# A change to a kernel

A Trainium2 kernel in raw Bass. Each change is traced through the code before it is run; then its result is given, and at the end why.

## The inputs

From the reference program:

~~~python
kernel_name = 'mk_gnn_ffn_d1_gnn_r32_d85fd0'
~~~

The reference program's inputs, by name, type and shape:

~~~text
x: float32 [625, 512]
src: int32 [10625]
dst: int32 [10625]
edge_type_8: int32 [10625]
L0_gnn_W_self: float32 [512, 512]
L0_gnn_b_self: float32 [512]
L0_gnn_W_rel: float32 [16, 512, 512]
L0_gnn_b_rel: float32 [16, 512]
L0_ffn_router_w: float32 [16, 512]
L0_ffn_gate_w: float32 [16, 512, 1024]
L0_ffn_up_w: float32 [16, 512, 1024]
L0_ffn_down_w: float32 [16, 1024, 512]
~~~

## The kernel

This version passes the check below. Parts that the changes do not touch are left out, as marked.

~~~python
from contextlib import ExitStack
import concourse.bass as bass
from concourse import mybir
F32 = mybir.dt.float32
F32R = mybir.dt.float32r
F16 = mybir.dt.float16
I32 = mybir.dt.int32
U32 = mybir.dt.uint32
ALU = mybir.AluOpType
ACT = mybir.ActivationFunctionType
AX = mybir.AxisListType
P = 128
N, D = 625, 512
TP, T = 125, 5
KC = D // P
R = 8
E = 10625
EP, EC = 125, 85
WIN = 18
NW = 36
# ... lines 21 to 29 left out
NX, F = 16, 1024
SLOTS = T * P
FC = F // P
MAXOV = (2 * N - NX) // P
TILES = NX + MAXOV
# ... lines 35 to 41 stand in the diff
    with ctx:
        def sb(name, shape, dt, c=ctx):
            return c.enter_context(nc.sbuf_tensor(name, shape, dt))
        def ps(name, shape, dt, c):
            return c.enter_context(nc.psum_tensor(name, shape, dt))
        def sem(name):
            return ctx.enter_context(nc.semaphore(name))
# ... lines 49 to 51 left out
        ident = sb("ident", [P, P], F32)
        ident16 = sb("ident16", [P, P], F16)
        ones = sb("ones", [P, P], F32)
        x_sb = sb("x_sb", [TP, T, D], F32)
        agg_whole = sb("agg_whole", [P, T, D], F32)
        agg_sb = agg_whole[0:TP]
# ... lines 58 to 61 left out
        before = sb("before", [TP, TP], F16)
        ones16 = sb("ones16", [TP, TP], F16)
        slot_iota = sb("slot_iota", [TP, P], F16)
# ... lines 65 to 84 stand in the diff
        t_full, wt_hi, wt_lo = sem("t_full"), sem("wt_hi"), sem("wt_lo")
        a_ready, at_ready = sem("a_ready"), sem("at_ready")
        h_full, h_hi, h_lo = sem("h_full"), sem("h_hi"), sem("h_lo")
# ... lines 88 to 97 stand in the diff
        slots_full, slots_ready, list_ready = sem("slots_full"), sem("slots_ready"), sem("list_ready")
        loaded = {k: [sem(f"{k}{i}_loaded") for i in range(2)] for k in "gud"}
# ... lines 100 to 117 left out
        def normalize(dve, xs, xn, nth, prepare=None):
            v = nc.vector
            for t in range(T + 1):
                if t < T:
                    if prepare:
                        link("dve", dve, prepare(t))
                    link("dve", dve, v.bn_stats(stats[:, t], xs[:, t]))
                    link("dve", dve, v.bn_aggr(meanvar[:, t], stats[:, t]))
                    v.tensor_scalar(rstd[:, t:t + 1], meanvar[:, t, 1:2], LN_EPS, None, ALU.add).then_inc(var_ready, 1)
                if t > 0:
                    dve.wait_ge(root_ready, T * nth + t)
                    link("dve", dve, v.reciprocal(rstd[:, t - 1:t], rstd[:, t - 1:t]))
                    v.tensor_scalar(xn[:, t - 1], xs[:, t - 1], meanvar[:, t - 1, 0:1], rstd[:, t - 1:t],
                                    ALU.subtract, ALU.mult).then_inc(ln_ready, 1)
        def root(act, nth, t):
            act.wait_ge(var_ready, T * nth + t + 1)
            nc.scalar.activation(rstd[:, t:t + 1], rstd[:, t:t + 1], ACT.Sqrt).then_inc(root_ready, 1)
        with ExitStack() as g:
# ... lines 136 to 151 stand in the diff
                e_src = sb("e_src", [EP, EC], I32, f)
                e_dst = sb("e_dst", [EP, EC + 1], I32, f)
                e_type = sb("e_type", [EP, EC], I32, f)
# ... lines 155 to 161 left out
                win_f = sb("win_f", [EP, NW + 1], F32, f)
                counts = sb("counts", [EP, NW + 2], F32, f)
                crow = sb("crow", [1, NW + 2], F32, f)
# ... lines 165 to 174 stand in the diff
                    return p_t[:, t, 0:KC * TP].rearrange("p (c n) -> p c n", c=KC)
# ... lines 176 to 192 stand in the diff
                                 e_pack[:].rearrange("p c k -> p (c k)")).then_inc(edges_stored, 16)
# ... lines 194 to 196 left out
                    sp.dma_start(y_dram[NX * P:TILES * P, :].rearrange("(c p) d -> p c d", p=P),
                                 zero_rows[:].unsqueeze(1).to_broadcast([P, MAXOV, D])).then_inc(later_cleared, 16)
                    for i in range(2):
                        sp.dma_start(stage_gate[:, 2 * i:2 * i + 2], gate_w[0].rearrange("(c p) f -> p c f", p=P)[:, 2 * i:2 * i + 2]
# ... lines 201 to 208 stand in the diff
                    nc.gpsimd.iota(iota_i[:], [[1, PAIRS * KEYS]], base=0, channel_multiplier=0).then_inc(consts_ready, 1)
                    nc.gpsimd.memset(ones[:], 1.0).then_inc(consts_ready, 1)
                    pool.wait_ge(consts_ready, 3)
                    nc.gpsimd.affine_select(out=ident[:], in_=ones[:], compare_op=ALU.is_equal, fill=0.0, base=0,
# ... lines 213 to 220 stand in the diff
                    nc.gpsimd.iota(token_id_i[:], [[TP, T]], base=0, channel_multiplier=1)
                    link("pool", pool, nc.gpsimd.iota(expert_iota_i[:], [[1, NX]], base=0, channel_multiplier=0))
                    nc.gpsimd.tensor_copy(token_id[:], token_id_i[:])
                    nc.gpsimd.tensor_copy(expert_iota[:], expert_iota_i[:])
# ... lines 225 to 230 stand in the diff
                    dve.wait_ge(edge_loaded, 64)
                    dve.wait_ge(consts_ready, 2)
                    link("dve", dve, v.tensor_scalar(e_winf[:], e_dst[:, 0:EC], (WIN - 1) / 2, 1 / WIN, ALU.subtract, ALU.mult))
# ... lines 234 to 241 left out
                    v.tensor_copy(win_f[:], iota_i[0:EP, 0:NW + 1])
                    v.tensor_reduce(counts[:, NW + 1:NW + 2], below[:, 0, :], AX.X, ALU.add)
                    v.scalar_tensor_tensor(e_pack[:, :, 1], e_pair[:], -float(PAIR), e_src[:], ALU.mult, ALU.add)
# ... lines 245 to 255 stand in the diff
                    link("dve", dve, v.tensor_reduce(flags[:, 0:1], cdiff[:], AX.X, ALU.max))
                    link("dve", dve, v.tensor_scalar(flags[:, 1:2], flags[:, 0:1], float(CAP), None, ALU.is_gt))
                    link("dve", dve, v.tensor_tensor(flags[:, 2:3], flags[:, 1:2], crow[:, NW + 1:NW + 2], ALU.add))
# ... lines 259 to 289 stand in the diff
                src_hot = sb("src_hot", [P, 2, CH, PAIR], F16, f)
# ... lines 291 to 295 left out
                degree_t = sb("degree_t", [2 * R, N], F32, f)
                zero_row = sb("zero_row", [1, D], F32R, f)
# ... lines 298 to 304 stand in the diff
                    with nc.Block() as block:
# ... lines 306 to 336 stand in the diff
                            v.memset(zero_row[:].bitcast(F32), 0.0).then_inc(zero_ready, 1)
                            def window(q, k):
                                dve.wait_ge(win_loaded[k], 16 * q + 16)
                                if not (isinstance(q, int) and q == 0 and k < 2):
                                    dve.wait_ge(a_full, 4 * q + k - 1)
                                for c in range(CH):
                                    v.tensor_scalar(key_hot[:, k % 2, c], iota_row[:], win_key[:, bass.ds(4 * q + k, 1)],
                                                    win_edges[:, k, c, 0:1], ALU.add, ALU.is_equal)
# ... lines 345 to 371 stand in the diff
                            v.tensor_scalar(offs[:, 0:NW], offs[:, 0:NW], float(CAP), None, ALU.add)
                            def steps(r, last):
                                for n in range(2 * T):
# ... lines 375 to 383 stand in the diff
                            dve.wait_ge(deg_full, 1)
                            v.tensor_copy(degree_t[:, 0:4 * TP], p_tr[0:2 * R, 0:4 * TP])
                            v.tensor_copy(degree_t[:, 4 * TP:N], p_h[0:2 * R, 0, 0:TP]).then_inc(deg_copied, 1)
# ... lines 387 to 399 stand in the diff
                            def a_direct(r, st):
                                s.activation(lhs_a[:, st], a16[:, st, r, 0:N] if isinstance(r, int) else a16[:, st, bass.ds(r, 1), 0:N].rearrange("p a n -> p (a n)"),
                                             ACT.Copy, accum_out=degree[:, st, bass.ds(r, 1)]).then_inc(a_ready, 1)
                            def a_turned(r, dt, full):
                                act.wait_ge(t_full, full)
                                s.activation(lhs_at[:, dt].rearrange("p (t n) -> p t n", t=T), p_tr16[:, :, 0:TP], ACT.Copy,
                                             accum_out=degree[:, dt, bass.ds(r + R, 1)]).then_inc(at_ready, 1)
                            def store_counts(q, k):
                                act.wait_ge(a_full, 4 * q + k + 1)
                                for x in range(2):
                                    tiles = (T + 1 - x) // 2
                                    i = s.copy(a16[:, x::2, :, bass.ds((4 * q + k) * WIN, WIN)],
# ... lines 412 to 426 stand in the diff
                                    store_counts(q, k)
                            act.wait_ge(a_stored, NW)
# ... lines 429 to 449 stand in the diff
                            steps(R - 1, True)
# ... lines 451 to 460 stand in the diff
                                                    a16[:, st, bass.ds(r, 1), dt * TP:(dt + 1) * TP].rearrange("p a n -> p (a n)"),
                                                    ident16[0:TP, 0:TP])
                                i.then_inc(t_full, 1)
                            def split_product(o, slot, t, dc, start, stop):
                                at = slice(t * TP, (t + 1) * TP)
                                m.matmul(o, xt_hi[:, dc, at], wt_hi_sb[:, slot, dc], start=start, stop=False)
                                m.matmul(o, xt_hi[:, dc, at], wt_lo_sb[:, slot, dc], start=False, stop=False)
                                return m.matmul(o, xt_lo[:, dc, at], wt_hi_sb[:, slot, dc], start=False, stop=stop)
# ... lines 469 to 478 left out
                            def window(q, k):
                                pe.wait_ge(onehot_ready, 4 * q + k + 1)
                                if not (isinstance(q, int) and q == 0 and k < 2):
                                    pe.wait_ge(a_stored, 4 * q + k - 1)
                                for x in range(2):
                                    wide = (T + 1 - x) // 2 * KEYS
                                    for c in range(CH):
# ... lines 486 to 512 stand in the diff
                                    window(q, k)
                            pe.wait_ge(a_stored, NW)
                            pe.wait_ge(zero_ready, 1)
                            for t in range(T):
                                m.matmul(p_agg[0:TP, t], zero_row[:, 0:TP], zero_row[:], start=True, stop=False)
                            def steps(r, last):
# ... lines 519 to 542 stand in the diff
                                    else:
# ... lines 544 to 552 stand in the diff
                                steps(r, False)
                            steps(R - 1, True)
                            pe.wait_ge(at_ready, R * T)
                            pe.wait_ge(a_ready, R * T)
                            for t in range(T):
                                o = p_tr[0:2 * R, t * TP:(t + 1) * TP] if t < 4 else p_h[0:2 * R, 0, 0:TP]
                                i = m.transpose(o, degree[:, t], ident[0:TP, 0:TP])
# ... lines 560 to 566 stand in the diff
        with ExitStack() as g:
# ... lines 568 to 581 left out
            hs_lo = sb("hs_lo", [P, FC, P], F32R, g)
# ... lines 583 to 589 stand in the diff
            hot = sb("hot", [TP, 2, T, NX], F32, g)
# ... lines 591 to 618 left out
            def w_piece(k, e, i):
                w = w_dram[k][e] if isinstance(e, int) else w_dram[k][bass.ds(e, 1)].rearrange("a r f -> (a r) f")
                rows = w.shape[0] // 2
# ... lines 622 to 631 left out
            with ExitStack() as f:
                p_gate = ps("p_gate", [P, F], F32, f)
                p_up = ps("p_up", [P, F], F32, f)
                p_ht = ps("p_ht", [P, F], F32, f)
# ... lines 636 to 642 stand in the diff
                block = f.enter_context(nc.Block())
                @block.sync
                def _(sp):
# ... lines 646 to 697 left out
                    last = listed(n - 1)
                    for i in range(2):
                        sp.wait_ge(split_lo["g"], 2 * n - 1 + i)
                        sp.dma_start(as_down(half(stage["g"], "g", i)), w_piece("d", last, i)).then_inc(loaded["g"][i], 16)
                @block.gpsimd
                def _(pool):
                    q = nc.gpsimd
                    def gather(e, at):
                        q.tensor_copy(column[:], slot_token[:, bass.ds(at, 1)]).then_inc(column_copied, 1)
# ... lines 707 to 721 left out
                def _(dve):
# ... lines 723 to 730 stand in the diff
                        dve.wait_ge(split_hi[k], 2 * e + i + 1)
                        v.tensor_tensor(half(w_lo[k][:], k, i), staged(k, e, i), half(w_hi[k][:], k, i).bitcast(F32),
                                        ALU.subtract).then_inc(split_lo[k], 1)
                    def x_low(e):
                        dve.wait_ge(xt_hi_ready, e + 1)
                        v.tensor_tensor(xs_lo[:].rearrange("p c n -> p (c n)"), p_x[:], xs_hi[:].rearrange("p c n -> p (c n)").bitcast(F32),
                                        ALU.subtract).then_inc(xt_lo_ready, 1)
                    def hidden(e):
                        dve.wait_ge(done["u"], e + 1)
                        for i in range(2):
                            dve.wait_ge(silu_ready, 2 * e + i + 1)
                            v.tensor_tensor(hid[:, i * 512:(i + 1) * 512], silu[:, i * 512:(i + 1) * 512], p_up[:, i * 512:(i + 1) * 512],
                                            ALU.mult).then_inc(hid_ready, 1)
                    def h_low(e):
                        for i in range(2):
                            dve.wait_ge(ht_hi_ready, 2 * e + i + 1)
                            v.tensor_tensor(hs_lo[:, 4 * i:4 * i + 4].rearrange("p c n -> p (c n)"), p_ht[:, i * 512:(i + 1) * 512],
                                            hs_hi[:, 4 * i:4 * i + 4].rearrange("p c n -> p (c n)").bitcast(F32),
                                            ALU.subtract).then_inc(ht_lo_ready, 1)
# ... lines 750 to 765 left out
                    v.tensor_tensor(mask[:, 0:T], hot[:, 0], hot[:, 1], ALU.add).then_inc(mask_ready, 1)
                    v.tensor_tensor(gap[:], best[:, 1], best[:, 0], ALU.subtract).then_inc(gap_ready, 1)
# ... lines 768 to 821 left out
                    v.tensor_scalar(later_tiles[:], end[0:1, GROUPS - 1:GROUPS], float(NX), None, ALU.subtract).then_inc(list_ready, 1)
# ... lines 823 to 873 left out
                def _(act):
                    s = nc.scalar
                    def high(k, e, i, past=False):
# ... lines 877 to 882 left out
                        s.copy(half(w_hi[k][:], k, i), staged(k, e, i)).then_inc(split_hi[k], 1)
                    def x_high(e):
                        act.wait_ge(xt_full, e + 1)
                        s.copy(xs_hi[:].rearrange("p c n -> p (c n)"), p_x[:]).then_inc(xt_hi_ready, 1)
# ... lines 887 to 892 left out
                    def h_high(e):
                        for i in range(2):
                            act.wait_ge(ht_full, 2 * e + i + 1)
                            s.copy(hs_hi[:, 4 * i:4 * i + 4].rearrange("p c n -> p (c n)"), p_ht[:, i * 512:(i + 1) * 512]).then_inc(ht_hi_ready, 1)
                    def y_copy(e, first):
# ... lines 898 to 900 left out
                        s.copy(y_sb[:], p_y[:]).then_inc(y_copied, 1)
                        act.wait_ge(y_copied, e + 1)
                        act.dma_start(y_dram[bass.ds(e * P, P), :], y_sb[:]).then_inc(y_stored, 16)
                    def x2_copy(t):
                        act.wait_ge(x2_full, t + 1)
                        s.copy(xt2[:, t % 2].rearrange("p c n -> p (c n)"), p_t[t % 2]).then_inc(x2_copied, 1)
# ... lines 907 to 920 left out
                    s.copy(slot_token[:], p_slots).then_inc(slots_ready, 1)
# ... lines 922 to 961 left out
                    act.sem_inc(all_stored, 1)
# ... lines 963 to 972 stand in the diff
                            i = m.matmul(p_logits[:, t], xt2[:, t % 2, dc], router_t[:, dc], start=(dc == 0), stop=(dc == KC - 1))
# ... lines 974 to 1012 left out
                    def down(e, first, last=False):
                        key, at = ("g", e + 1) if last else ("d", e)
                        hi, lo = [as_down(w[key][:]) for w in (w_hi, w_lo)]
                        if not first:
                            pe.wait_ge(y_copied, e)
                        for c in range(FC):
                            if c % 4 == 0:
                                pe.wait_ge(ht_lo_ready, 2 * e + c // 4 + 1)
                                pe.wait_ge(split_lo[key], 2 * at + c // 4 + 1)
# ... lines 1022 to 1046 left out
            with ExitStack() as f:
                rows = [stage["g"].rearrange("p c f -> p (c f)")[0:TP, 0:T * D].rearrange("p (t d) -> p t d", t=T),
# ... lines 1049 to 1051 left out
                def _(pool):
                    for t in range(T):
                        for c, signal in enumerate((first_loaded, second_loaded)):
                            nc.gpsimd.indirect_dma_start(rows[c][:, t], None, y_dram,
                                                         bass.IndirectOffsetOnAxis(ap=y_at[:, c * T + t:c * T + t + 1].bitcast(U32), axis=0)
                                                         ).then_inc(signal[t], 16)
                @block.vector
                def _(dve):
                    v = nc.vector
                    for t in range(T):
# ... lines 1062 to 1064 left out
                        v.scalar_tensor_tensor(x_sb[:, t], rows[1][:, t], weight[:, 1, t:t + 1], x_sb[:, t], ALU.mult, ALU.add).then_inc(combined, 1)
                @block.sync
                def _(sp):
                    for t in range(T):
                        sp.wait_ge(combined, t + 1)
                        sp.dma_start(out[t * TP:(t + 1) * TP, :], x_sb[:, t]).then_inc(out_stored, 16)
                    sp.wait_ge(out_stored, 16 * T)
NAMES = ["x", "src", "dst", "edge_type_8", "L0_gnn_W_self", "L0_gnn_b_self", "L0_gnn_W_rel", "L0_gnn_b_rel",
         "L0_ffn_router_w", "L0_ffn_gate_w", "L0_ffn_up_w", "L0_ffn_down_w"]
def kernel(**inputs):
    import numpy as np
# ... lines 1076 to 1082 stand in the diff
    result = run_bass_kernel_spmd(nc, [arrays], core_ids=[0])
    return result.results[0]["out"]
~~~

## The check

Each version is built for the chip and then run in the instruction-level simulator with its race detector on. The run must end, and the outputs must be finite and agree with the reference within bounds. A version can fail by a data race, a semaphore race, a deadlock, NaN or inf, wrong values, a read of memory that it has not written, or a refusal by the build. The simulator fills memory that was never written with NaN and refuses most reads of bytes that still belong to an earlier tile.

## Change 1, to the kernel above

~~~diff
--- before.py
+++ after.py
@@ -35,7 +35,7 @@
 FIXED = 1
 AHEAD = 8
 GROUPS = NX + FIXED
-B_SELF = 32
+MAIN = 112
 LN_EPS = 1e-5
 def build(nc, x, src, dst, edge_type, w_self, b_self, w_rel, b_rel, router_w, gate_w, up_w, down_w, out):
     ctx = ExitStack()
@@ -65,20 +65,22 @@
         expert_iota = sb("expert_iota", [TP, NX], F32)
         tile_iota = sb("tile_iota", [1, TILES], F32)
         token_id = sb("token_id", [TP, T], F32)
-        router_sb = sb("router_sb", [NX, D], F32)
+        router_t = sb("router_t", [P, KC, NX], F32)
         chain = {e: sem(f"{e}_chain") for e in ("dve", "act", "pool")}
         consts_ready = sem("consts_ready")
         x_loaded = sem("x_loaded")
         edge_loaded = sem("edge_loaded")
         small_loaded = sem("small_loaded")
-        first_w_loaded = sem("first_w_loaded")
+        self_w_loaded, first_w_loaded = sem("self_w_loaded"), sem("first_w_loaded")
+        self_w_hi, self_w_lo, xt_ready = sem("self_w_hi"), sem("self_w_lo"), sem("xt_ready")
+        self_full, self_taken = sem("self_full"), sem("self_taken")
+        self_bias_loaded = sem("self_bias_loaded")
         edges_packed, edges_stored = sem("edges_packed"), sem("edges_stored")
         var_ready, root_ready, ln_ready = sem("var_ready"), sem("root_ready"), sem("ln_ready")
         tr_full, tr_hi, tr_lo = sem("tr_full"), sem("tr_hi"), sem("tr_lo")
         count_ready, count_full = sem("count_ready"), sem("count_full")
         zero_ready = sem("zero_ready")
         next_w_loaded = sem("next_w_loaded")
-        self_full, self_added = sem("self_full"), sem("self_added")
         win_loaded = [sem(f"win_loaded{i}") for i in range(4)]
         onehot_ready, a_full, a_stored = sem("onehot_ready"), sem("a_full"), sem("a_stored")
         wa_loaded, wb_loaded = sem("wa_loaded"), sem("wb_loaded")
@@ -88,10 +90,9 @@
         deg_full, deg_copied, agg_full = sem("deg_full"), sem("deg_copied"), sem("agg_full")
         agg_added = sem("agg_added")
         round_sems = range(zero_ready.num, agg_added.num + 1)
-        assert len(round_sems) == 25
+        assert len(round_sems) == 23
         route_consts = sem("route_consts")
         later_cleared = sem("later_cleared")
-        router_full, router_copied = sem("router_full"), sem("router_copied")
         x2_full, x2_copied, logits_full = sem("x2_full"), sem("x2_copied"), sem("logits_full")
         ln2_stored, gap_ready, exp_ready = sem("ln2_stored"), sem("gap_ready"), sem("exp_ready")
         mask_ready, rank_full, places_ready = sem("mask_ready"), sem("rank_full"), sem("places_ready")
@@ -136,16 +137,15 @@
             a16 = sb("a16", [TP, T, R, NPAD], F16, g)
             xt_hi = sb("xt_hi", [P, KC, N], F32R, g)
             xt_lo = sb("xt_lo", [P, KC, N], F32R, g)
-            w_nat = sb("w_nat", [P, 2, 4, D], F32, g)
+            w_nat = sb("w_nat", [P, 2, KC, D], F32, g)
             wt_hi_sb = sb("wt_hi_sb", [P, 2, KC, D], F32R, g)
             wt_lo_sb = sb("wt_lo_sb", [P, 2, KC, D], F32R, g)
             iota_row = sb("iota_row", [P, PAIRS * KEYS], F16, g)
             win_key = sb("win_key", [P, NW], F32, g)
             offs = sb("offs", [1, NW + 1], I32, g)
-            bias = sb("bias", [B_SELF + 1, D], F32, g)
-            first = sb("first", [P, 1], F32, g)
-            def load_first(sp, slot, signal):
-                sp.dma_start(w_nat[:, slot], (w_self if slot else w_rel[R]).rearrange("(c p) d -> p c d", p=P)).then_inc(signal, 16)
+            bias = sb("bias", [2 * R, D], F32, g)
+            def load_first(sp, signal):
+                sp.dma_start(w_nat[:, 0], w_rel[R].rearrange("(c p) o -> p c o", p=P)).then_inc(signal, 16)
             with ExitStack() as f:
                 xn = sb("xn", [TP, T, D], F32, f)
                 iota_i = sb("iota_i", [P, PAIRS * KEYS], I32, f)
@@ -165,10 +165,12 @@
                 cdiff = sb("cdiff", [1, NW], F32, f)
                 flags = sb("flags", [1, 4], F32, f)
                 zero_rows = sb("zero_rows", [P, D], F32, f)
+                bias_self = sb("bias_self", [1, D], F32, f)
                 token_id_i = sb("token_id_i", [TP, T], I32, f)
                 expert_iota_i = sb("expert_iota_i", [TP, NX], I32, f)
                 p_t = ps("p_t", [P, T, 512], F32, f)
                 p_count = ps("p_count", [P, 512], F32, f)
+                p_self = ps("p_self", [P, 2, 512], F32, f)
                 def token_columns(a, t):
                     return a[:, :, t * TP:(t + 1) * TP]
                 def turned(t):
@@ -176,17 +178,19 @@
                 block = f.enter_context(nc.Block())
                 @block.sync
                 def _(sp):
+                    rows = x.rearrange("(t p) d -> p t d", p=TP)
+                    sp.dma_start(x_sb[0:MAIN], rows[0:MAIN]).then_inc(x_loaded, 16)
+                    sp.dma_start(x_sb[MAIN:TP], rows[MAIN:TP]).then_inc(x_loaded, 16)
                     sp.dma_start(e_src[:], src.rearrange("(p c) -> p c", p=EP)).then_inc(edge_loaded, 16)
                     sp.dma_start(e_type[:], edge_type.rearrange("(p c) -> p c", p=EP)).then_inc(edge_loaded, 16)
                     sp.wait_ge(consts_ready, 1)
                     sp.dma_start(e_dst[0:EP - 1, :], bass.AP(dst.tensor, 0, [[EC, EP - 1], [1, EC + 1]])).then_inc(edge_loaded, 16)
                     sp.dma_start(e_dst[EP - 1:EP, 0:EC], dst[(EP - 1) * EC:E].rearrange("(a b) -> a b", a=1)).then_inc(edge_loaded, 16)
-                    sp.dma_start(x_sb[:], x.rearrange("(t p) d -> p t d", p=TP)).then_inc(x_loaded, 16)
-                    sp.dma_start(router_sb[:], router_w).then_inc(small_loaded, 16)
-                    sp.dma_start(bias[0:2 * R], b_rel).then_inc(small_loaded, 16)
-                    sp.dma_start(bias[B_SELF:B_SELF + 1], b_self.rearrange("(a d) -> a d", a=1)).then_inc(small_loaded, 16)
-                    load_first(sp, 1, first_w_loaded)
-                    load_first(sp, 0, first_w_loaded)
+                    sp.dma_start(w_nat[:, 1], w_self.rearrange("(c p) o -> p c o", p=P)).then_inc(self_w_loaded, 16)
+                    sp.dma_start(bias_self[:], b_self.rearrange("(a d) -> a d", a=1)).then_inc(self_bias_loaded, 16)
+                    load_first(sp, first_w_loaded)
+                    sp.dma_start(bias[:], b_rel).then_inc(small_loaded, 16)
+                    sp.dma_start(router_t[:], router_w.rearrange("(c p) e -> p c e", p=P)).then_inc(small_loaded, 16)
                     sp.wait_ge(edges_packed, 1)
                     sp.wait_ge(consts_ready, 5)
                     sp.dma_start(edges_dram[0:E, :].rearrange("(p c) k -> p (c k)", p=EP),
@@ -201,8 +205,8 @@
                                      ).then_inc(loaded["g"][i], 16)
                     sp.wait_ge(edges_stored, 32)
                     sp.wait_ge(later_cleared, 16)
-                    sp.wait_ge(small_loaded, 48)
-                    sp.wait_ge(first_w_loaded, 32)
+                    sp.wait_ge(small_loaded, 32)
+                    sp.wait_ge(first_w_loaded, 16)
                 @block.gpsimd
                 def _(pool):
                     nc.gpsimd.memset(e_dst[:], 1 << 20).then_inc(consts_ready, 1)
@@ -213,8 +217,6 @@
                                             pattern=[[-1, P]], channel_multiplier=1).then_inc(consts_ready, 1)
                     nc.gpsimd.memset(e_pad[:], -1.0).then_inc(consts_ready, 1)
                     nc.gpsimd.memset(zero_rows[:], 0.0).then_inc(route_consts, 1)
-                    nc.gpsimd.memset(agg_sb[:], 0.0)
-                    nc.gpsimd.memset(first[:], 1.0)
                     nc.gpsimd.affine_select(out=before[:], in_=ones[0:TP, 0:TP], compare_op=ALU.is_gt, fill=0.0, base=0,
                                             pattern=[[1, TP]], channel_multiplier=-1)
                     nc.gpsimd.tensor_copy(ones16[:], ones[0:TP, 0:TP])
@@ -225,6 +227,10 @@
                     pool.wait_ge(consts_ready, 5)
                     nc.gpsimd.tensor_copy(slot_iota[:], iota_i[0:TP, 0:P])
                     nc.gpsimd.tensor_copy(tile_iota[:], iota_i[0:1, 0:TILES])
+                    for dc in range(KC):
+                        pool.wait_ge(self_w_hi, dc + 1)
+                        nc.gpsimd.tensor_tensor(wt_lo_sb[:, 1, dc], w_nat[:, 1, dc], wt_hi_sb[:, 1, dc].bitcast(F32),
+                                                ALU.subtract).then_inc(self_w_lo, 1)
                 @block.vector
                 def _(dve):
                     v = nc.vector
@@ -245,11 +251,22 @@
                     link("dve", dve, v.scalar_tensor_tensor(e_key[:], e_type[:], float(WIN), e_in[:], ALU.mult, ALU.add))
                     link("dve", dve, v.scalar_tensor_tensor(e_key[:], e_pair[:], float(KEYS), e_key[:], ALU.mult, ALU.add))
                     v.scalar_tensor_tensor(e_pack[:, :, 0], e_winf[:], float(KEY), e_key[:], ALU.mult, ALU.add).then_inc(edges_packed, 1)
+                    dve.wait_ge(x_loaded, 32)
+                    normalize(dve, x_sb, xn, 0)
+                    def low_columns(t):
+                        dve.wait_ge(tr_hi, t + 1)
+                        v.tensor_tensor(token_columns(xt_lo, t), turned(t), token_columns(xt_hi, t).bitcast(F32),
+                                        ALU.subtract).then_inc(xt_ready, 1)
+                    def take_self(t):
+                        dve.wait_ge(self_full, t + 1)
+                        v.tensor_copy(agg_sb[:, t], p_self[0:TP, t % 2]).then_inc(self_taken, 1)
+                    for t in range(T):
+                        low_columns(t)
                     link("dve", dve, v.tensor_tensor(below[:], e_winf[:].unsqueeze(1).to_broadcast([EP, NW + 1, EC]),
                                                     win_f[:].unsqueeze(2).to_broadcast([EP, NW + 1, EC]), ALU.is_lt))
                     v.tensor_reduce(counts[:, 0:NW + 1], below[:], AX.X, ALU.add).then_inc(count_ready, 1)
-                    dve.wait_ge(x_loaded, 16)
-                    normalize(dve, x_sb, xn, 0)
+                    take_self(0)
+                    take_self(1)
                     dve.wait_ge(count_full, 1)
                     link("dve", dve, v.tensor_copy(crow[:], p_count[0:1, 0:NW + 2]))
                     link("dve", dve, v.tensor_tensor(cdiff[:], crow[:, 1:NW + 1], crow[:, 0:NW], ALU.subtract))
@@ -259,31 +276,50 @@
                     link("dve", dve, v.tensor_scalar(flags[:, 3:4], flags[:, 2:3], 0.0, None, ALU.is_equal))
                     v.tensor_scalar(offs[:, 0:NW], crow[:, 0:NW], flags[:, 3:4], None, ALU.mult)
                     v.tensor_scalar(offs[:, NW:NW + 1], flags[:, 3:4], float(1 - ROUNDS), float(ROUNDS), ALU.mult, ALU.add)
-                    for t in range(T):
-                        dve.wait_ge(tr_hi, t + 1)
-                        v.tensor_tensor(token_columns(xt_lo, t), turned(t), token_columns(xt_hi, t).bitcast(F32),
-                                        ALU.subtract)
+                    for t in range(2, T):
+                        take_self(t)
                 @block.scalar
                 def _(act):
                     s = nc.scalar
                     for t in range(T):
                         root(act, 0, t)
-                    act.wait_ge(consts_ready, 4)
-                    s.copy(ident16[:], ident[:])
+                    act.wait_ge(self_w_loaded, 16)
+                    for dc in range(KC):
+                        s.copy(wt_hi_sb[:, 1, dc], w_nat[:, 1, dc]).then_inc(self_w_hi, 1)
                     for t in range(T):
                         act.wait_ge(tr_full, t + 1)
                         s.copy(token_columns(xt_hi, t), turned(t)).then_inc(tr_hi, 1)
+                    act.wait_ge(consts_ready, 4)
+                    s.copy(ident16[:], ident[:])
                 @block.tensor
                 def _(pe):
                     m = nc.tensor
-                    pe.wait_ge(count_ready, 1)
                     pe.wait_ge(consts_ready, 4)
-                    m.matmul(p_count[0:1, 0:NW + 2], ones[0:EP, 0:1], counts[:], start=True, stop=True).then_inc(count_full, 1)
                     for t in range(T):
                         pe.wait_ge(ln_ready, t + 1)
                         for dc in range(KC):
                             i = m.transpose(p_t[:, t, dc * TP:(dc + 1) * TP], xn[:, t, dc * P:(dc + 1) * P], ident[0:TP, 0:TP])
                         i.then_inc(tr_full, 1)
+                    def self_product(t):
+                        if t >= 2:
+                            pe.wait_ge(self_taken, t - 1)
+                        o, at = p_self[0:TP, t % 2], slice(t * TP, (t + 1) * TP)
+                        m.matmul(o, ones[0:1, 0:TP], bias_self[:], start=True, stop=False)
+                        pe.wait_ge(xt_ready, t + 1)
+                        for dc in range(KC):
+                            m.matmul(o, xt_hi[:, dc, at], wt_hi_sb[:, 1, dc], start=False, stop=False)
+                            m.matmul(o, xt_lo[:, dc, at], wt_hi_sb[:, 1, dc], start=False, stop=False)
+                            if t == 0:
+                                pe.wait_ge(self_w_lo, dc + 1)
+                            i = m.matmul(o, xt_hi[:, dc, at], wt_lo_sb[:, 1, dc], start=False, stop=(dc == KC - 1))
+                        i.then_inc(self_full, 1)
+                    pe.wait_ge(self_bias_loaded, 16)
+                    self_product(0)
+                    self_product(1)
+                    pe.wait_ge(count_ready, 1)
+                    m.matmul(p_count[0:1, 0:NW + 2], ones[0:EP, 0:1], counts[:], start=True, stop=True).then_inc(count_full, 1)
+                    for t in range(2, T):
+                        self_product(t)
             with ExitStack() as f:
                 win_edges = sb("win_edges", [P, 4, CH, 2], F32, f)
                 key_hot = sb("key_hot", [P, 2, CH, PAIRS * KEYS], F16, f)
@@ -298,7 +334,6 @@
                 p_agg = ps("p_agg", [P, T, 512], F32, f)
                 p_h = ps("p_h", [P, 2, 512], F32, f)
                 p_tr = ps("p_tr", [P, 512], F32, f)
-                p_first = [p_tr[:], p_agg[:, 4], p_h[:, 1], p_h[:, 0]]
                 p_tr16 = p_tr[0:TP].bitcast(F16)[:, 0:T * (TP + 1)].rearrange("p (t n) -> p t n", t=T)
                 rounds = nc.values_load(offs[0:1, NW:NW + 1], min_val=1, max_val=ROUNDS)
                 with nc.Fori(0, rounds):
@@ -306,31 +341,28 @@
                         @block.sync
                         def _(sp):
                             def w_load(slot, m, signal):
-                                sp.dma_start(w_nat[:, slot], w_rel[m].rearrange("(c p) d -> p c d", p=P)
+                                sp.dma_start(w_nat[:, slot], w_rel[m].rearrange("(c p) o -> p c o", p=P)
                                              if isinstance(m, int) else
-                                             w_rel[bass.ds(m, 1)].rearrange("a (c p) d -> p (a c) d", p=P)).then_inc(signal, 16)
+                                             w_rel[bass.ds(m, 1)].rearrange("a (c p) o -> p (a c) o", p=P)).then_inc(signal, 16)
                             def window(q, k):
                                 at = sp.value_load(offs[0:1, bass.ds(4 * q + k, 1)], min_val=0, max_val=EDGES - CAP)
                                 sp.dma_start(win_edges[:, k], edges_dram[bass.ds(at, CAP), :].rearrange("(p c) k -> p c k", c=CH)
                                              ).then_inc(win_loaded[k], 16)
                             for k in range(4):
                                 window(0, k)
-                            sp.wait_ge(t_full, KC)
                             w_load(1, 0, wb_loaded)
                             with sp.Fori(1, NW // 4) as q:
                                 for k in range(4):
                                     sp.wait_ge(onehot_ready, 4 * q + k - 3)
                                     window(q, k)
                             with sp.Fori(0, R - 1) as r:
-                                sp.wait_ge(t_full, 13 * r + 8)
+                                sp.wait_ge(wt_lo, 8 * r + KC)
                                 w_load(0, r + R + 1, wa_loaded)
-                                sp.wait_ge(t_full, 13 * r + 15)
+                                sp.wait_ge(wt_lo, 8 * r + 2 * KC)
                                 w_load(1, r + 1, wb_loaded)
-                            sp.wait_ge(t_full, 13 * (R - 1) + 8)
-                            load_first(sp, 0, next_w_loaded)
-                            sp.wait_ge(t_full, 13 * (R - 1) + 15)
-                            load_first(sp, 1, next_w_loaded)
-                            sp.wait_ge(next_w_loaded, 32)
+                            sp.wait_ge(wt_lo, 8 * (R - 1) + KC)
+                            load_first(sp, next_w_loaded)
+                            sp.wait_ge(next_w_loaded, 16)
                         @block.vector
                         def _(dve):
                             v = nc.vector
@@ -345,27 +377,18 @@
                                 for c in range(CH):
                                     i = v.tensor_scalar(src_hot[:, k % 2, c], iota_row[:, 0:PAIR], win_edges[:, k, c, 1:2], None, ALU.is_equal)
                                 i.then_inc(onehot_ready, 1)
-                            def w_low(slot, dc, hi, bank=p_tr[:]):
+                            def w_low(slot, dc, hi):
                                 dve.wait_ge(wt_hi, hi)
-                                v.tensor_tensor(wt_lo_sb[:, slot, dc], bank, wt_hi_sb[:, slot, dc].bitcast(F32),
+                                v.tensor_tensor(wt_lo_sb[:, slot, dc], w_nat[:, slot, dc], wt_hi_sb[:, slot, dc].bitcast(F32),
                                                 ALU.subtract).then_inc(wt_lo, 1)
                             def h_low(n, hi):
                                 dve.wait_ge(h_hi, hi)
                                 v.tensor_tensor(h_lo_sb[:, n % 2], p_h[0:TP, n % 2], h_hi_sb[:, n % 2].bitcast(F32),
                                                 ALU.subtract).then_inc(h_lo, 1)
-                            for dc in range(KC):
-                                w_low(1, dc, dc + 1, p_first[dc])
-                            for q in range(T + 1):
-                                for k in range(4):
-                                    window(q, k)
-                                    if q > 0 and k == 1:
-                                        dve.wait_ge(self_full, q)
-                                        v.scalar_tensor_tensor(agg_sb[:, q - 1], p_h[0:TP, (q - 1) % 2], first[0:TP], agg_sb[:, q - 1],
-                                                               ALU.mult, ALU.add).then_inc(self_added, 1)
-                                    if q == T and k >= 2:
-                                        for dc in (2 * k - 4, 2 * k - 3):
-                                            w_low(0, dc, KC + dc + 1, p_first[dc])
-                            with dve.Fori(T + 1, NW // 4) as q:
+                            for k in range(4):
+                                window(0, k)
+                                w_low(0, k, k + 1)
+                            with dve.Fori(1, NW // 4) as q:
                                 for k in range(4):
                                     window(q, k)
                             h_low(0, 1)
@@ -375,9 +398,9 @@
                                     if n < 2 * T - 1 or not last:
                                         h_low(n + 1, 10 * r + n + 2)
                                     if n < KC:
-                                        w_low(1, n, 8 * r + 8 + n + 1)
+                                        w_low(1, n, 8 * r + KC + n + 1)
                                     if n >= T and n < T + KC and not last:
-                                        w_low(0, n - T, 8 * r + 12 + n - T + 1)
+                                        w_low(0, n - T, 8 * r + 2 * KC + n - T + 1)
                             with dve.Fori(0, R - 1) as r:
                                 steps(r, False)
                             steps(R - 1, True)
@@ -387,13 +410,11 @@
                             for t in range(T):
                                 dve.wait_ge(agg_full, t + 1)
                                 v.tensor_tensor(agg_sb[:, t], agg_sb[:, t], p_agg[0:TP, t], ALU.add).then_inc(agg_added, 1)
-                            v.memset(first[:], 0.0)
                         @block.scalar
                         def _(act):
                             s = nc.scalar
-                            def w_high(slot, dc, full, bank=p_tr[:]):
-                                act.wait_ge(t_full, full)
-                                s.copy(wt_hi_sb[:, slot, dc], bank).then_inc(wt_hi, 1)
+                            def w_high(slot, dc):
+                                s.copy(wt_hi_sb[:, slot, dc], w_nat[:, slot, dc]).then_inc(wt_hi, 1)
                             def h_high(n, full):
                                 act.wait_ge(h_full, full)
                                 s.copy(h_hi_sb[:, n % 2], p_h[0:TP, n % 2]).then_inc(h_hi, 1)
@@ -412,15 +433,10 @@
                                                p_agg[0:TP, 2 * (k % 2) + x, 0:tiles * KEYS].rearrange("p (t r d) -> p t r d", t=tiles, r=R))
                                 i.then_inc(a_stored, 1)
                             for dc in range(KC):
-                                w_high(1, dc, dc + 1, p_first[dc])
-                            with act.Fori(0, T) as q:
+                                w_high(0, dc)
+                            with act.Fori(0, T + 1) as q:
                                 for k in range(4):
                                     store_counts(q, k)
-                            for k in range(4):
-                                store_counts(T, k)
-                                if k < 2:
-                                    for dc in (2 * k, 2 * k + 1):
-                                        w_high(0, dc, KC + dc + 1, p_first[dc])
                             h_high(0, 1)
                             with act.Fori(T + 1, NW // 4) as q:
                                 for k in range(4):
@@ -429,21 +445,20 @@
                             for st in range(T):
                                 a_direct(0, st)
                             def steps(r, last):
-                                base = 13 * r + 8
-                                g = 0
                                 for n in range(2 * T):
                                     if n < 2 * T - 1 or not last:
                                         h_high(n + 1, 10 * r + n + 2)
                                     if n < KC:
-                                        g += 1
-                                        w_high(1, n, base + g)
+                                        if n == 0:
+                                            act.wait_ge(wb_loaded, 16 * r + 16)
+                                        w_high(1, n)
                                     if n < T:
-                                        g += 1
-                                        a_turned(r, n, base + g)
+                                        a_turned(r, n, T * r + n + 1)
                                     if n >= T and not last:
                                         if n < T + KC:
-                                            g += 1
-                                            w_high(0, n - T, base + g)
+                                            if n == T:
+                                                act.wait_ge(wa_loaded, 16 * r + 16)
+                                            w_high(0, n - T)
                                         a_direct(r + 1, n - T)
                             with act.Fori(0, R - 1) as r:
                                 steps(r, False)
@@ -451,10 +466,6 @@
                         @block.tensor
                         def _(pe):
                             m = nc.tensor
-                            def w_turn(slot, dc, bank=p_tr[:]):
-                                for oc in range(4):
-                                    i = m.transpose(bank[:, oc * P:(oc + 1) * P], w_nat[:, slot, oc, dc * P:(dc + 1) * P], ident[:])
-                                i.then_inc(t_full, 1)
                             def a_turn(r, dt):
                                 for st in range(T):
                                     i = m.transpose(p_tr16[:, st, 0:TP],
@@ -486,27 +497,12 @@
                                         i = m.matmul(p_agg[0:TP, 2 * (k % 2) + x, 0:wide], src_hot[:, k % 2, c, x * TP:(x + 1) * TP],
                                                      key_hot[:, k % 2, c, 0:wide], start=(c == 0), stop=(c == CH - 1))
                                 i.then_inc(a_full, 1)
-                            for dc in range(KC):
-                                w_turn(1, dc, p_first[dc])
-                            for t in range(T):
-                                if t >= 2:
-                                    pe.wait_ge(self_added, t - 1)
-                                if t == 0:
-                                    pe.wait_ge(wt_lo, KC)
-                                m.matmul(p_h[0:TP, t % 2], ones[B_SELF:B_SELF + 1, 0:TP], bias[B_SELF:B_SELF + 1], start=True, stop=False)
+                            for k in range(4):
+                                window(0, k)
+                            with pe.Fori(1, T + 1) as q:
                                 for k in range(4):
-                                    i = split_product(p_h[0:TP, t % 2], 1, t, k, start=False, stop=(k == KC - 1))
-                                    if k == KC - 1:
-                                        i.then_inc(self_full, 1)
-                                    window(t, k)
-                            for k in range(4):
-                                window(T, k)
-                                if k == 1:
-                                    pe.wait_ge(self_added, T)
-                                if k < 2:
-                                    w_turn(0, 2 * k, p_first[2 * k])
-                                    w_turn(0, 2 * k + 1, p_first[2 * k + 1])
-                            pe.wait_ge(wt_lo, 2 * KC)
+                                    window(q, k)
+                            pe.wait_ge(wt_lo, KC)
                             h_product(0)
                             with pe.Fori(T + 1, NW // 4) as q:
                                 for k in range(4):
@@ -519,24 +515,10 @@
                                 for n in range(2 * T):
                                     if n < 2 * T - 1 or not last:
                                         if n + 1 == T:
-                                            pe.wait_ge(wt_lo, 8 * r + 12)
+                                            pe.wait_ge(wt_lo, 8 * r + 2 * KC)
                                         if n + 1 == 2 * T:
-                                            pe.wait_ge(wt_lo, 8 * r + 16)
+                                            pe.wait_ge(wt_lo, 8 * r + 3 * KC)
                                         h_product((n + 1) % (2 * T))
-                                    if n < KC:
-                                        if n == 0:
-                                            pe.wait_ge(wb_loaded, 16 * r + 16)
-                                            pe.wait_ge(wt_lo, 8 * r + 8)
-                                        else:
-                                            pe.wait_ge(at_ready, 5 * r + n)
-                                        w_turn(1, n)
-                                    if T <= n < T + KC and not last:
-                                        if n == T:
-                                            pe.wait_ge(wa_loaded, 16 * r + 16)
-                                            pe.wait_ge(at_ready, 5 * r + T)
-                                        else:
-                                            pe.wait_ge(wt_lo, 8 * r + 12 + n - T)
-                                        w_turn(0, n - T)
                                     pe.wait_ge(h_lo, 10 * r + n + 1)
                                     if n < T:
                                         pe.wait_ge(a_ready, 5 * r + n + 1)
@@ -544,9 +526,7 @@
                                         pe.wait_ge(at_ready, 5 * r + n - T + 1)
                                     add_messages(n)
                                     if n < T:
-                                        if n < KC:
-                                            pe.wait_ge(wt_lo, 8 * r + 8 + n + 1)
-                                        else:
+                                        if n:
                                             pe.wait_ge(at_ready, 5 * r + n)
                                         a_turn(r, n)
                             with pe.Fori(0, R - 1) as r:
@@ -560,7 +540,7 @@
                             i.then_inc(deg_full, 1)
                             pe.wait_ge(deg_copied, 1)
                             for t in range(T):
-                                m.matmul(p_agg[0:TP, t], degree_t[:, t * TP:(t + 1) * TP], bias[0:2 * R],
+                                m.matmul(p_agg[0:TP, t], degree_t[:, t * TP:(t + 1) * TP], bias[:],
                                          start=False, stop=True).then_inc(agg_full, 1)
                     nc.all_engine_barrier(sems_to_clear=round_sems)
         w_dram = {"g": gate_w, "u": up_w, "d": down_w}
@@ -583,7 +563,6 @@
             y_sb = sb("y_sb", [P, D], F32, g)
             ahead = [a.rearrange("p (c f) -> p c f", f=F)
                      for a in (agg_whole[:].rearrange("p t d -> p (t d)")[:, 0:2 * F], gate_ahead[:])]
-            router_t = sb("router_t", [P, KC, NX], F32, g)
             logits = sb("logits", [TP, T, NX], F32, g)
             rest = sb("rest", [TP, T, NX], F32, g)
             cand = sb("cand", [TP, T, NX], F32, g)
@@ -636,7 +615,6 @@
                 p_x = ps("p_x", [P, 512], F32, f)
                 p_y = ps("p_y", [P, 512], F32, f)
                 p_t = [p_gate[:, 0:KC * TP], p_gate[:, 512:512 + KC * TP]]
-                p_router = p_y[:, 0:KC * NX].rearrange("p (c e) -> p c e", c=KC)
                 p_logits = p_up[0:TP, 0:T * NX].rearrange("p (t e) -> p t e", t=T)
                 p_rank = p_ht[0:TP, 0:(T + 1) * NX].rearrange("p (t e) -> p t e", t=T + 1)
                 p_slots = p_up[:, 512:512 + T * NX]
@@ -723,8 +701,6 @@
                     v = nc.vector
                     def add_relu(t):
                         return v.scalar_tensor_tensor(x_sb[:, t], agg_sb[:, t], 0.0, x_sb[:, t], ALU.max, ALU.add)
-                    dve.wait_ge(router_full, 1)
-                    v.tensor_copy(router_t[:], p_router).then_inc(router_copied, 1)
                     v.memset(mask[:, T], 0.0)
                     normalize(dve, x_sb, xn2, 1, add_relu)
                     def low(k, e, i):
@@ -963,10 +939,6 @@
                 @block.tensor
                 def _(pe):
                     m = nc.tensor
-                    for dc in range(KC):
-                        i = m.transpose(p_router[:, dc], router_sb[:, dc * P:(dc + 1) * P], ident[0:NX, 0:NX])
-                    i.then_inc(router_full, 1)
-                    pe.wait_ge(router_copied, 1)
                     def token_logits(t):
                         pe.wait_ge(x2_copied, t + 1)
                         for dc in range(KC):
@@ -1076,7 +1048,8 @@
     from concourse import bacc
     from concourse.bass_utils import run_bass_kernel_spmd
     nc = bacc.Bacc("TRN2", target_bir_lowering=False, num_devices=1)
-    arrays = {f"in_{n}": np.ascontiguousarray(inputs[n]) for n in NAMES}
+    turned = {"L0_gnn_W_self": (1, 0), "L0_gnn_W_rel": (0, 2, 1), "L0_ffn_router_w": (1, 0)}
+    arrays = {f"in_{n}": np.ascontiguousarray(np.transpose(inputs[n], turned[n]) if n in turned else inputs[n]) for n in NAMES}
     args = [nc.dram_tensor(n, a.shape, mybir.dt.from_np(a.dtype), kind="ExternalInput").ap() for n, a in arrays.items()]
     out = nc.dram_tensor("out", (N, D), F32, kind="ExternalOutput").ap()
     build(nc, *args, out)
~~~

### Trace

1. Hunks in order.
- `B_SELF` goes and `MAIN = 112` comes.
- `router_sb` is replaced by an outer `router_t`. New semaphores are `self_w_loaded`, `self_w_hi`, `self_w_lo`, `xt_ready`, `self_taken` and `self_bias_loaded`. `self_full` moves and `self_added` goes.
- The round-semaphore assert drops to 23, and the router semaphores go.
- `w_nat` holds weights already transposed. `bias` shrinks to 2R rows and `first` goes. `bias_self` and `p_self` (2 banks) arrive.
- First block: SP load order, Pool low halves, DVE order and `take_self`, ACT high halves, PE self products.
- Round block: `p_first`, `w_turn` and the self work go, and the counts of `t_full`, `wt_hi` and `wt_lo` change.
- Tail: router transposes go, and the host transposes three inputs.

2. Layout. The old code turned `w_nat[:, slot, oc, dc*P:...]` into rows d and columns o. The host now gives `W_self` as (d, o) and `W_rel` as (m, d, o). `"(c p) o -> p c o"` therefore puts d = 128c+p on partition p, and `wt_hi_sb[:, slot, dc]` receives [128, 512] over o. The router input becomes (512, 16), and `"(c p) e -> p c e"` gives the [P, 4, 16] that the matmul over `router_t[:, dc]` reads. The values match the old ones.

3. PSUM and SBUF. First block: `p_t` 5 banks, `p_count` 1, `p_self` 2, total 8. The round block takes 5+2+1 = 8, so nothing outer is held. In SBUF the first block loses `router_sb` (2048 B) and `first`, and gains `bias_self` (2048 B) and `router_t` (256 B). The growth is about a quarter KiB, and the left-out sizes prevent a total.

4. Assert. From `zero_ready` to `agg_added`: 2, then 4 `win_loaded` (6), then 3 (9), `wa`/`wb` (11), `t_full`/`wt_hi`/`wt_lo` (14), `a_ready`/`at_ready` (16), three h (19), three deg/agg (22), `agg_added` (23). The count holds.

5. SP loads. Two x DMAs share `x_loaded`, but DVE waits for the full 32. `edge_loaded` still gets 64. `small_loaded` gets 32 and `first_w_loaded` 16, both awaited at the block's end. `bias_self` has its own semaphore, awaited by PE.

6. Could PE read `wt_hi_sb[:, 1]` before ACT writes it, since PE never waits on `self_w_hi`? PE waits `xt_ready >= t+1`. DVE raises that after `tr_hi >= t+1`, and ACT raises that on a copy issued after all four weight copies. The Trainium skill's PSUM page gives ScalarE and VectorE queues as strict FIFO, so the chain covers the high halves. `self_w_lo >= dc+1` guards each low half at t = 0, and later t follow in PE order.

7. Pool. `nc.gpsimd.tensor_tensor(wt_lo_sb[:, 1, dc], w_nat..., wt_hi_sb...bitcast(F32), ALU.subtract)` has only SBUF operands. The GPSIMD page's ban concerns PSUM. Its reads follow `self_w_hi`, which follows `self_w_loaded >= 16`. Whether an F32R output from this engine is accepted, the Trainium skill does not say; a small risk stays open.

8. Is there a cycle in the first block? DVE normalizes with ACT's roots, and PE turns all five tiles. ACT copies weights, then tiles. DVE makes five `xt_ready` and one `count_ready`, then waits `self_full` 1 and 2. PE does products 0 and 1 with no `self_taken` wait, then `count_ready` is already due and `count_full` follows. DVE passes `count_full`. Product 2 needs `self_taken` 1, product 3 needs 2, product 4 needs 3; `take_self(2)` needs only `self_full` 3. All finish.

9. Banks. Product 2 rewrites `p_self` bank 0 after `take_self(0)`. Product 3 waits for `take_self(1)`, product 4 for `take_self(2)`. In `p_t`, ACT reads bank t after `tr_full`, and DVE reads it after ACT's `tr_hi`. No two engines share a bank unordered.

10. Removed memset of `agg_sb`: who writes it before `agg_sb + p_agg`? `take_self` copies all five [125, 512] slices. It runs once before the rounds, so the self term enters once without `first`. The moved DVE pair is also supplied: `win_f` and `e_winf` precede linked operations, and `count_ready` is raised after both parts of `counts`.

11. Round start. `w_high(0, 0..3)` raises `wt_hi` to 4, `w_low(0,k,k+1)` raises `wt_lo` to 4, and PE waits `KC`. The first block's SP wait protects `w_nat[:, 0]`. `w_load(1, 0, ...)` has no wait now, but its former readers lie before the block boundary or round barrier. Windows run q = 0, 1..5, then 6..8 on PE. ACT stores 0..5, takes `h_high(0,1)`, then stores 6..8. Window(6,0) needs `a_stored` 23 of 24 made, so no cycle forms.

12. Weight counts. For r = 0, slot 1 makes `wt_hi` 5..8 and slot 0 makes 9..12, matching `8r+KC+n+1` and `8r+2*KC+n-T+1`. SP reloads slot 0 at `wt_lo` 4 and slot 1 at 8. For r = 3 those are 28 and 32. Last r = 7: slot 0 is finished at 60, when `load_first` fires; slot 1 reaches 64, which PE awaits. `wb_loaded` reaches 16·8 = 128 as ACT asks, and `wa_loaded` 112 at r = 6.

13. `w_turn` once delayed ACT's overwrite of weights in use. What replaces it? At n = T, ACT first waits `h_full >= 10r+T+2`, so product T+1 is complete and products 0..4 on slot 0 are too, since matmuls complete in order. At n = 0 it waits product 1 of r, after the previous r's slot 1 products. The body of `h_product` is left out; this slot split is read from its `wt_lo` waits. DVE's low write follows `wt_hi`.

14. `t_full` now rises only in `a_turn`: r = 0 asks 1..5, r = 7 asks 36..40. `p_tr16` reuse is guarded by `at_ready >= 5r+n` for n > 0. For n = 0, the former r's last `add_messages` waited `5(r-1)+T = 5r`. `lhs_at[:, 0]` is rewritten only after turn (r,0), which PE issued behind those messages. `lhs_a` is rewritten after `h_high(n+1)`, behind `add_messages(n-1)`.

15. Tail. `router_t` arrived with `small_loaded` 32. The `router_copied` wait guarded only the router copy, so its removal exposes nothing printed. `bias[:]` keeps the 16 rows that `degree_t` meets.

16. Every traced count and ordering closes. The riskiest new access is PE's read of `wt_hi_sb[:, 1]`, closed by `pe.wait_ge(xt_ready, t + 1)` behind ACT's ordered copies. What remains open is Pool's F32R output and the unseen space total. The forecast is a pass.

Verdict before the run: it passes the check (chance of passing: 84 in 100).

### Result

The version passed the check. It also gave the right result on a Trainium2 chip.

## Why change 1 passed

A near version failed with a semaphore race:

~~~text
SemaphoreRace: PE (I-270) waits for semaphore $106 small_loaded >= 16, which can be met by SP (I-60) (incremented it to 16) and also by SP (I-63) (incremented it to 48): on hardware the wait may pass after either.
~~~

From that version to this one (the hunks that bear on the fault; 2 others are left out):

~~~diff
--- before.py
+++ after.py
@@ -75,4 +75,5 @@
         self_w_hi, self_w_lo, xt_ready = sem("self_w_hi"), sem("self_w_lo"), sem("xt_ready")
         self_full, self_taken = sem("self_full"), sem("self_taken")
+        self_bias_loaded = sem("self_bias_loaded")
         edges_packed, edges_stored = sem("edges_packed"), sem("edges_stored")
         var_ready, root_ready, ln_ready = sem("var_ready"), sem("root_ready"), sem("ln_ready")
@@ -187,5 +188,5 @@
                     sp.dma_start(e_dst[EP - 1:EP, 0:EC], dst[(EP - 1) * EC:E].rearrange("(a b) -> a b", a=1)).then_inc(edge_loaded, 16)
                     sp.dma_start(w_nat[:, 1], w_self.rearrange("(c p) o -> p c o", p=P)).then_inc(self_w_loaded, 16)
-                    sp.dma_start(bias_self[:], b_self.rearrange("(a d) -> a d", a=1)).then_inc(small_loaded, 16)
+                    sp.dma_start(bias_self[:], b_self.rearrange("(a d) -> a d", a=1)).then_inc(self_bias_loaded, 16)
                     load_first(sp, first_w_loaded)
                     sp.dma_start(bias[:], b_rel).then_inc(small_loaded, 16)
@@ -205,5 +206,5 @@
                     sp.wait_ge(edges_stored, 32)
                     sp.wait_ge(later_cleared, 16)
-                    sp.wait_ge(small_loaded, 48)
+                    sp.wait_ge(small_loaded, 32)
                     sp.wait_ge(first_w_loaded, 16)
                 @block.gpsimd
@@ -313,5 +314,5 @@
                             i = m.matmul(o, xt_hi[:, dc, at], wt_lo_sb[:, 1, dc], start=False, stop=(dc == KC - 1))
                         i.then_inc(self_full, 1)
-                    pe.wait_ge(small_loaded, 16)
+                    pe.wait_ge(self_bias_loaded, 16)
                     self_product(0)
                     self_product(1)
~~~

The easiest place to break was the first block's bias read. PE takes `bias_self` at its first self product, while `bias` and `router_t` may still be loading.

In the near version all three DMAs incremented `small_loaded`, up to 48, and PE waited only `>= 16`. The message names that wait and says both SP I-60 (to 16) and SP I-63 (to 48) can meet it. I-60 is likely the `bias_self` load and I-63 the `router_t` load.

The message shows the rule at work for loads that each add 16, like these: an increment that the wait does not count must be ordered after the wait or after the increments that it counts, or either may meet the wait. The Trainium skill's DMA page gives the chip's side: completion is not FIFO per issuing engine, and DMAs in flight that share a semaphore can fill its count before the first has landed. PE could then have used a bias row not yet written; that outcome was not run.

Here `bias_self` alone increments `self_bias_loaded`, and `pe.wait_ge(self_bias_loaded, 16)` asks for its full count. `small_loaded` keeps two DMAs, 32 in all, and its wait in this block asks for all 32. The two x loads share `x_loaded` safely in the same way, because DVE waits for the full 32.

The trace in hindsight. The forecast was right. Step 5 decided it: "`bias_self` has its own semaphore, awaited by PE", with full totals for `x_loaded` and `small_loaded`. It did not spell out why a partial wait on a semaphore shared by unordered loads would fail, and step 16 ranked the `wt_hi_sb` read as riskier.

The 23 semaphores, the `wt_lo` end value 64, `wb_loaded` 128, `wa_loaded` 112 and `t_full` 36..40 all recount.

The build and the chip result settle step 7's doubt over Pool's F32R output and step 3's open space total. Step 13 rested on the left-out body of `h_product`. Step 6 took the end of earlier ACT copies from the FIFO queue, an inference.

To carry over. When loads are regrouped so that one consumer starts before the others have landed, list every DMA that increments its semaphore: the wait must ask for the full sum, or each load it does not count must be ordered after the wait or after the loads it counts, or the early load needs a semaphore of its own.
